# Reordering the Vector and Tensor engine work inside each attention step: softmax denominator, mask-tile construction and the last value group

A Trainium2 kernel in raw Bass, reviewed for correctness before it was run.

## The reference

~~~python
import numpy as np
import jax
import jax.numpy as jnp
def _softmax(x, axis=-1):
    return jax.nn.softmax(x, axis=axis)
def _gelu(x):
    return jax.nn.gelu(x, approximate=True)
def _silu(x):
    return jax.nn.silu(x)
def _sigmoid(x):
    return jax.nn.sigmoid(x)
def _layernorm(x, axis=-1, eps=1e-05):
    m = jnp.mean(x, axis=axis, keepdims=True)
    v = jnp.var(x, axis=axis, keepdims=True)
    return (x - m) / jnp.sqrt(v + eps)
def _scatter_add(tgt, idx, src, axis=0):
    return tgt.at[idx].add(src)
def _segment_sum(src, seg, n):
    return jax.ops.segment_sum(src, seg, n)
kernel_name = 'mk_adj_resnorm_d1_adj_r2_cd0312'
def setup_inputs(seed: int=0):
    np.random.seed(seed)
    _w = jnp.asarray
    def _rec_inputs():
        import jax
        import jax.numpy as jnp
        _gk = jax.random.key(seed)
        x = -0.000929 + 1 * jax.random.normal(jax.random.fold_in(_gk, 1), (2048, 256), jnp.float32)
        _a = jax.random.bernoulli(jax.random.fold_in(_gk, 2), 0.00390625, (2048, 2048))
        _af = _a.astype(jnp.float32)
        _af = _af * jax.random.uniform(jax.random.fold_in(_gk, 3), (2048, 2048), jnp.float32, 0.05, 5.22011)
        adj = _af
        return (x, adj)
    x, adj = _rec_inputs()
    def _L0_gnn_setup():
        import jax, jax.numpy as jnp
        import numpy as np
        N = 1024
        HID = 256
        H = 8
        key = jax.random.key(seed)
        ks = jax.random.split(key, 8)
        x = jax.random.normal(ks[0], (N, HID), dtype=jnp.float32)
        sp = jax.random.normal(ks[1], (N, N), dtype=jnp.float32)
        zero_mask = jax.random.uniform(ks[2], (N, N)) < 0.2
        spatial_encoding = jnp.where(zero_mask, 0.0, sp)
        edge_encoding = jax.random.normal(ks[3], (N, N), dtype=jnp.float32)
        s = 1.0 / np.sqrt(HID)
        Wq = jax.random.normal(ks[4], (HID, HID * H), dtype=jnp.float32) * s
        Wk = jax.random.normal(ks[5], (HID, HID * H), dtype=jnp.float32) * s
        Wv = jax.random.normal(ks[6], (HID, HID * H), dtype=jnp.float32) * s
        Wout = jax.random.normal(ks[7], (HID * H, HID), dtype=jnp.float32) * (1.0 / np.sqrt(HID * H))
        return {'x': x, 'spatial_encoding': spatial_encoding, 'edge_encoding': edge_encoding, 'Wq': Wq, 'Wk': Wk, 'Wv': Wv, 'Wout': Wout}
    _L0_gnn_all = _L0_gnn_setup()
    _L0_gnn_in = {k: v for k, v in _L0_gnn_all.items() if k in ('Wq', 'Wk', 'Wv', 'Wout')}
    del _L0_gnn_all
    return {'x': x, 'adj': adj, 'L0_gnn_Wq': _L0_gnn_in['Wq'], 'L0_gnn_Wk': _L0_gnn_in['Wk'], 'L0_gnn_Wv': _L0_gnn_in['Wv'], 'L0_gnn_Wout': _L0_gnn_in['Wout']}
def reference(x, adj, L0_gnn_Wq, L0_gnn_Wk, L0_gnn_Wv, L0_gnn_Wout):
    import jax
    import jax.numpy as jnp
    def _L0_gnn_ref(x, spatial_encoding, edge_encoding, Wq, Wk, Wv, Wout):
        import jax, jax.numpy as jnp
        import numpy as np
        N = 1024
        HID = 256
        H = 8
        n, d = x.shape
        h = Wq.shape[1] // d
        scale = d ** (-0.5)
        q = (x @ Wq).reshape(h, n, d)
        k = (x @ Wk).reshape(h, n, d)
        v = (x @ Wv).reshape(h, n, d)
        a = jnp.einsum('hnd,hmd->hnm', q, k) * scale
        a = a + spatial_encoding + edge_encoding
        mask = spatial_encoding == 0.0
        a = jnp.where(mask, -1000000.0, a)
        a = jax.nn.softmax(a, axis=-1)
        a = jnp.where(mask, 0.0, a)
        out = jnp.einsum('hnm,hmd->hnd', a, v)
        out = out.transpose(1, 0, 2).reshape(n, h * d)
        return out @ Wout
    x = _layernorm(x + _L0_gnn_ref(x, adj, adj, L0_gnn_Wq, L0_gnn_Wk, L0_gnn_Wv, L0_gnn_Wout), axis=-1)
    return x
_drawn_inputs = setup_inputs
def setup_inputs(seed=0):
    import zlib
    import numpy as np
    out = dict(_drawn_inputs(seed))
    spreads = {}
    factors = {}
    for name, (base, spread) in spreads.items():
        noise = np.random.default_rng([zlib.crc32(name.encode()), seed]).standard_normal(out[name].shape)
        drawn = base * np.exp(spread * noise) if base else spread * noise
        out[name] = jnp.asarray(drawn.astype(out[name].dtype))
    for name, factor in factors.items():
        out[name] = (out[name] * factor).astype(out[name].dtype)
    return out
~~~

## The kernel before

This version passed the check below.

~~~python
from contextlib import ExitStack
import concourse.bass as bass
from concourse import mybir
F32 = mybir.dt.float32
F32R = mybir.dt.float32r
ALU = mybir.AluOpType
ACT = mybir.ActivationFunctionType
AX_X = mybir.AxisListType.X
P = 128
BANK = 512
HI, LO = 0, 1
BIG = 2.0 ** 100
FLOOR = -1.0e6
NO_FLOOR = -(2.0 ** 120)
LOWEST = -3.0e38
EPS = 1e-5
def columns(w, c, size):
    return w.rearrange("(k p) n -> p k n", p=P)[:, :, bass.ds(c * size, size)]
def graph_attention_layernorm(nc, x, adj, wq, wk, wv, wout, out):
    N, D = x.shape
    H = wq.shape[1] // D
    C = N // (N // H)
    R = N // H
    KC = D // P
    HALVES = R // P
    TILES = C * HALVES
    BANKS = N // BANK
    TPB = BANK // P
    SCALE = float(D) ** -0.5
    assert C == H and KC == 2 and HALVES == 2 and BANKS == 4 and BANK == KC * R
    with ExitStack() as ctx:
        def sem(name):
            return ctx.enter_context(nc.semaphore(name))
        def sbuf(name, shape, dt=F32, where=ctx):
            return where.enter_context(nc.sbuf_tensor(name, shape, dt))
        def scratch(name, shape, dt):
            return nc.dram_tensor(name, shape, dt, kind="Internal").ap()
        pieces = {name: scratch(name + "_split", [H, P, 2, KC, D], F32) for name in ("xt", "wout")}
        m_dram = scratch("m_dram", [TILES, P, N], F32)
        y_acc = sbuf("y_acc", [P, TILES, D])
        ident = sbuf("ident", [P, P])
        k0 = sbuf("k0", [P, 2, KC, N], F32R)
        v0 = sbuf("v0", [P, TILES, 2, D], F32R)
        q_split = sbuf("q_split", [P, 2, KC, R], F32R)
        vt_split = sbuf("vt_split", [P, 2, KC, R], F32R)
        piece_bufs = {n: sbuf(n, [P, 2, KC, D], F32R) for n in ("w_q", "w_k", "w_v", "w_out", "xt_q", "xt_kv")}
        raw = {n: sbuf("raw_" + n, [P, KC, D]) for n in ("w_q", "w_k", "w_v")}
        m_sb = sbuf("m_sb", [P, BANKS, BANK])
        t_p = sbuf("t_p", [P, N])
        zero_mark = sbuf("zero_mark", [P, BANK], mybir.dt.uint8)
        small = sbuf("small", [P, 160])
        taken = [0]
        def part_of_small(n):
            taken[0] += n
            return small[:, taken[0] - n:taken[0]]
        bank_max = part_of_small(BANKS + 1)
        neg_max, row_sum, floor_exp, denom, rdenom = (part_of_small(1) for _ in range(5))
        chunk_count = part_of_small(BANKS)
        count = part_of_small(TILES)
        no_mask = part_of_small(TILES + 1)
        bn = part_of_small(6)
        mean_var = part_of_small(2 * TILES).rearrange("p (t s) -> p t s", s=2)
        var_eps, std, rstd, newton = (part_of_small(TILES) for _ in range(4))
        bank = [ctx.enter_context(nc.psum_tensor(f"bank{b}", [P, BANK], F32)) for b in range(8)]
        score_bank, pt_bank, y_bank, proj_bank = bank[0:4], bank[4:6], bank[6], bank[7]
        loaded = {n: sem("loaded_" + n) for n in piece_bufs}
        m_loaded = [sem(f"m_loaded{b}") for b in range(BANKS)]
        q_done, k_done, vt_done, v_done = sem("q_done"), sem("k_done"), sem("vt_done"), sem("v_done")
        q_hi, k_hi, vt_hi, v_hi = sem("q_hi"), sem("k_hi"), sem("vt_hi"), sem("v_hi")
        q_lo, k_lo, vt_lo, v_lo = sem("q_lo"), sem("k_lo"), sem("vt_lo"), sem("v_lo")
        scores_done, scored = sem("scores_done"), sem("scored")
        w_hi = {n: sem("hi_" + n) for n in raw}
        w_lo = {n: sem("lo_" + n) for n in raw}
        raw_loaded = {n: sem("loaded_raw_" + n) for n in raw}
        adj_loaded = [sem(f"adj_loaded{i}") for i in range(BANKS)]
        marked, m_chunk, counted, m_stored = sem("marked"), sem("m_chunk"), sem("counted"), sem("m_stored")
        floor_copied, max_ready, exp_done, floor_done = (sem("floor_copied"), sem("max_ready"), sem("exp_done"),
                                                         sem("floor_done"))
        denom_ready, rdenom_ready = sem("denom_ready"), sem("rdenom_ready")
        floors_ready = sem("floors_ready")
        turned, pt_hi, pt_lo = sem("turned"), sem("pt_hi"), sem("pt_lo")
        y_done, y_half, y_added = sem("y_done"), sem("y_half"), sem("y_added")
        adj_rows = adj.rearrange("(f p c) j -> c f p j", f=HALVES, c=C)
        x_tokens = x.rearrange("(f p c) e -> f p c e", f=HALVES, c=C)
        out_tokens = out.rearrange("(f p c) e -> f p c e", f=HALVES, c=C)
        y_tokens = y_acc[:].rearrange("p (c f) e -> p f c e", f=HALVES)
        TERMS = [(a, b, k) for k in range(KC) for a, b in ((HI, HI), (HI, LO), (LO, HI))]
        def project(dst, left, right):
            for o in range(2):
                for i, (a, b, k) in enumerate(TERMS):
                    mm = nc.tensor.matmul(dst[:, o * R:(o + 1) * R], left[:, a, k, o * P:(o + 1) * P],
                                          right[:, b, k, :], start=(i == 0), stop=(i == len(TERMS) - 1))
            return mm
        def scores(k_both, f, b):
            for i, (a, kk, k) in enumerate(TERMS):
                mm = nc.tensor.matmul(score_bank[b][:], q_split[:, a, k, f * P:(f + 1) * P],
                                      k_both[:, kk, k, b * BANK:(b + 1) * BANK],
                                      start=(i == 0), stop=(i == len(TERMS) - 1))
            mm.then_inc(scores_done, 1)
        def hi_of(act, done, value, dst, src, hi_sem, scale=1.0):
            act.wait_ge(done, value)
            nc.scalar.activation(dst, src, ACT.Copy, scale=scale).then_inc(hi_sem, 1)
        def exp_tile(act, value):
            act.wait_ge(max_ready, value)
            nc.scalar.activation(t_p[:], t_p[:], ACT.Exp, bias=neg_max, scale=1.0,
                                 accum_out=row_sum).then_inc(exp_done, 1)
            nc.scalar.activation(floor_exp, bank_max[:, BANKS:BANKS + 1], ACT.Exp, bias=neg_max,
                                 scale=1.0).then_inc(floor_done, 1)
        def lo_of(dve, hi_sem, value, dst, hi, src, lo_sem, scale=None):
            dve.wait_ge(hi_sem, value)
            if scale is None:
                ins = nc.vector.tensor_tensor(dst, src, hi.bitcast(F32), ALU.subtract)
            else:
                ins = nc.vector.scalar_tensor_tensor(out=dst, in0=src, scalar=scale, in1=hi.bitcast(F32),
                                                     op0=ALU.mult, op1=ALU.subtract)
            ins.then_inc(lo_sem, 1)
        def score(b, tile):
            if b == 0:
                nc.vector.tensor_scalar(bank_max[:, BANKS:BANKS + 1], no_mask[:, bass.ds(tile, 1)], FLOOR, None,
                                        ALU.add).then_inc(floor_copied, 1)
            nc.vector.tensor_tensor_reduce(out=t_p[:, b * BANK:(b + 1) * BANK], in0=score_bank[b][:],
                                           in1=m_sb[:, b, :], scale=2.0, scalar=LOWEST, op0=ALU.add,
                                           op1=ALU.max, accum_out=bank_max[:, b:b + 1]).then_inc(scored, 1)
        def row_max(dve, value, floors):
            dve.wait_ge(floor_copied, floors)
            dve.wait_ge(scored, value)
            nc.vector.tensor_reduce(neg_max, bank_max, AX_X, ALU.max, negate=True).then_inc(max_ready, 1)
        def build_chunk(dve, v, q):
            rows = BANK // C
            s4 = v * BANKS if isinstance(v, int) else dve.snap(v * BANKS)
            dve.wait_ge(adj_loaded[q], v * 16 + 16)
            if not (isinstance(v, int) and v == 0 and q == 0):
                dve.wait_ge(m_chunk, s4 + q if q else s4)
            nc.vector.tensor_scalar(zero_mark[:], adj_chunk[q][:], 0.0, None, ALU.is_equal, ALU.add,
                                    accum_out=chunk_count[:, q:q + 1]).then_inc(marked, 1)
            dve.wait_ge(marked, s4 + (q + 1))
            if q == 0 and not (isinstance(v, int) and v == 0):
                dve.wait_ge(m_stored, v * 16)
            nc.vector.scalar_tensor_tensor(
                out=m_build[:].rearrange("p (c r) -> p c r", c=C)[:, :, q * rows:(q + 1) * rows],
                in0=zero_mark[:].rearrange("p (r c) -> p c r", c=C), scalar=-BIG,
                in1=adj_chunk[q][:].rearrange("p (r c) -> p c r", c=C),
                op0=ALU.mult, op1=ALU.add).then_inc(m_chunk, 1)
            if q == BANKS - 1:
                nc.vector.tensor_reduce(count[:, bass.ds(v, 1)], chunk_count, AX_X, ALU.add).then_inc(counted, 1)
                dve.wait_ge(counted, v + 1)
                nc.vector.tensor_scalar(no_mask[:, bass.ds(v, 1)], count[:, bass.ds(v, 1)], 0.0, NO_FLOOR,
                                        ALU.is_equal, ALU.mult).then_inc(floors_ready, 1)
        def k_part(k_both, part, c):
            return k_both[:, part, :, bass.ds(c * R, R)]
        def v_part(v_both, part, c):
            return v_both[:, bass.ds(c * HALVES, HALVES), part, :]
        def halves(bank_ap):
            return bank_ap[:].rearrange("p (o r) -> p o r", o=2)
        def load(sp, buf, src):
            sp.dma_start(piece_bufs[buf][:].bitcast(F32), src).then_inc(loaded[buf], 16)
        def load_raw(sp, name, c):
            w = {"w_q": wq, "w_k": wk, "w_v": wv}[name]
            sp.dma_start(raw[name][:], columns(w, c, D)).then_inc(raw_loaded[name], 16)
        def load_adj(sp, q, c, f):
            sp.dma_start(adj_chunk[q][:], adj_rows[c, f][:, q * BANK:(q + 1) * BANK]).then_inc(adj_loaded[q], 16)
        def store_m(sp, tile):
            sp.dma_start(m_dram[tile], m_build[:]).then_inc(m_stored, 16)
        def load_m(sp, b, tile):
            sp.dma_start(m_sb[:, b, :], m_dram[tile][:, b * BANK:(b + 1) * BANK]).then_inc(m_loaded[b], 16)
        KINDS = ("xt", "wv", "wk", "wout")
        early = ExitStack()
        raw_kinds = [(n, i) for n in KINDS for i in range(2)] + [("wq", 0)]
        early_raw, adj_chunk = {}, []
        for row in range(2 * KC):
            for _ in range(N // BANK - 1):
                n, i = raw_kinds.pop(0) if raw_kinds else ("unused", len(early_raw))
                early_raw[n, i] = sbuf(f"early_{n}{i}", [P, KC, D], where=early)
            adj_chunk.append(sbuf(f"adj_chunk{row}", [P, BANK], where=early))
        out_split = sbuf("out_split", [P, 2, KC, D], F32R, where=early)
        sbuf("unused_of_v", [P, (TILES - BANKS) * 2 * D - 2 * KC * D], where=early)
        m_build = sbuf("m_build", [P, N], where=early)
        early.close()
        k1 = sbuf("k1", [P, 2, KC, N], F32R)
        v1 = sbuf("v1", [P, TILES, 2, D], F32R)
        PT_SLOTS = 2
        pt = [sbuf(f"pt_{'hl'[part]}", [P, PT_SLOTS, BANK], F32R) for part in (HI, LO)]
        EARLY_TILES = 4
        early_loaded = {key: sem("loaded_early_%s%d" % key) for key in early_raw if key[0] != "unused"}
        ident_ready, ident_filled = sem("ident_ready"), sem("ident_filled")
        y_init, no_mask_copied = sem("y_init"), sem("no_mask_copied")
        xt_turned = sem("xt_turned")
        part_hi = {"xt": sem("hi_xt"), "wout": sem("hi_wout"), "wq": w_hi["w_q"], "wk": w_hi["w_k"], "wv": w_hi["w_v"]}
        part_lo = {"xt": sem("lo_xt"), "wout": sem("lo_wout"), "wq": w_lo["w_q"], "wk": w_lo["w_k"], "wv": w_lo["w_v"]}
        part_stored = {n: sem("stored_" + n) for n in ("xt", "wout")}
        w_src = {"wk": wk, "wq": wq, "wv": wv}
        def early_piece(name, i):
            if name in w_src:
                return columns(w_src[name], i, D)
            rows = x if name == "xt" else wout
            return rows[i * KC * P:(i + 1) * KC * P, :].rearrange("(a p) e -> p a e", p=P)
        def split_buf(name, c):
            return {"wv": piece_bufs["w_v"], "wk": piece_bufs["w_k"], "wq": piece_bufs["w_q"],
                    "wout": piece_bufs["w_out"] if c == 0 else out_split,
                    "xt": piece_bufs["xt_kv"] if c == 0 else piece_bufs["xt_q"]}[name]
        xt_banks = (score_bank[1], score_bank[2])
        with nc.Block() as block:
            @block.sync
            def _(sp):
                def load_early(name, c):
                    if c >= 2:
                        sp.wait_ge(xt_turned if name == "xt" else part_lo[name], c - 1)
                    sp.dma_start(early_raw[name, c % 2][:], early_piece(name, c)).then_inc(
                        early_loaded[name, c % 2], 16)
                def store(name, c):
                    sp.wait_ge(part_lo[name], c + 1)
                    sp.dma_start(pieces[name][c], split_buf(name, c)[:].bitcast(F32)).then_inc(part_stored[name], 16)
                for name in KINDS:
                    load_early(name, 0)
                for q in range(BANKS):
                    load_adj(sp, q, 0, 0)
                for name in KINDS:
                    load_early(name, 1)
                load_early("wq", 0)
                load_raw(sp, "w_q", 1)
                load_raw(sp, "w_k", 0)
                load_raw(sp, "w_v", 0)
                for c in range(C):
                    for name in ("wv", "wk"):
                        if c + 2 < C:
                            load_early(name, c + 2)
                    store("xt", c)
                    store("wout", c)
                    for name in ("xt", "wout"):
                        if c + 2 < C:
                            load_early(name, c + 2)
                    t = c // 2
                    for q in (2 * (c % 2), 2 * (c % 2) + 1):
                        sp.wait_ge(m_chunk, t * BANKS + q + 1)
                        load_adj(sp, q, (t + 1) // 2, (t + 1) % 2)
                    if c % 2 == 1:
                        store_m(sp, t)
                    if c == 2:
                        sp.wait_ge(m_stored, 16)
                        for b in range(BANKS):
                            load_m(sp, b, 0)
                        for f in range(HALVES):
                            sp.dma_start(y_tokens[:, f], x_tokens[f]).then_inc(y_init, 16)
                sp.wait_ge(part_stored["xt"], 16 * H)
                load(sp, "xt_q", pieces["xt"][0])
                sp.wait_ge(part_stored["wout"], 16 * H)
                sp.wait_ge(v_done, C)
                load(sp, "w_out", pieces["wout"][1])
                sp.wait_ge(q_done, 1)
                load(sp, "xt_kv", pieces["xt"][1])
                for b in range(BANKS):
                    sp.wait_ge(scored, b + 1)
                    load_m(sp, b, 1)
                for n in ("xt_q", "xt_kv", "w_out"):
                    sp.wait_ge(loaded[n], 16)
                sp.wait_ge(y_init, 32)
                sp.wait_ge(m_stored, 16 * EARLY_TILES)
            @block.gpsimd
            def _(pool):
                nc.gpsimd.memset(t_p[:, 0:P], 1.0).then_inc(ident_filled, 1)
                pool.wait_ge(ident_filled, 1)
                nc.gpsimd.affine_select(out=ident[:], in_=t_p[:, 0:P], compare_op=ALU.is_equal, fill=0.0, base=0,
                                        pattern=[[-1, P]], channel_multiplier=1).then_inc(ident_ready, 1)
                def lo_piece(name, c):
                    pool.wait_ge(part_hi[name], c + 1)
                    buf = split_buf(name, c)
                    nc.gpsimd.tensor_tensor(buf[:, LO], early_raw[name, c % 2][:], buf[:, HI].bitcast(F32),
                                            ALU.subtract).then_inc(part_lo[name], 1)
                for c in range(C):
                    lo_piece("wv", c)
                    lo_piece("wk", c)
                    lo_piece("wout", c)
                    if c == 0:
                        lo_piece("wq", 0)
            @block.scalar
            def _(act):
                def hi_piece(name, c):
                    if name == "xt":
                        act.wait_ge(xt_turned, c + 1)
                        src = halves(xt_banks[c % 2])
                    else:
                        act.wait_ge(early_loaded[name, c % 2], 16 * (c // 2 + 1))
                        src = early_raw[name, c % 2][:]
                    if name in ("xt", "wout") and c >= 2:
                        act.wait_ge(part_stored[name], 16 * c)
                    if name in ("wv", "wk") and c >= 1:
                        act.wait_ge({"wv": vt_done, "wk": k_done}[name], c)
                    nc.scalar.activation(split_buf(name, c)[:, HI], src, ACT.Copy).then_inc(part_hi[name], 1)
                hi_piece("wv", 0)
                hi_piece("wk", 0)
                hi_piece("xt", 0)
                hi_piece("wout", 0)
                hi_piece("wq", 0)
                for c in range(C):
                    more = c + 1 < C
                    hi_of(act, vt_done, c + 1, vt_split[:, HI], halves(pt_bank[0]), vt_hi)
                    if more:
                        hi_piece("wv", c + 1)
                    hi_of(act, k_done, c + 1, k_part(k0, HI, c), halves(score_bank[0]), k_hi)
                    if more:
                        hi_piece("wk", c + 1)
                        hi_piece("xt", c + 1)
                    hi_of(act, v_done, c + 1, v_part(v0, HI, c), halves(proj_bank), v_hi)
                    if more:
                        hi_piece("wout", c + 1)
                hi_of(act, q_done, 1, q_split[:, HI], halves(y_bank), q_hi, SCALE / 2)
                exp_tile(act, 1)
            @block.vector
            def _(dve):
                def lo_xt(c):
                    dve.wait_ge(part_hi["xt"], c + 1)
                    buf = split_buf("xt", c)
                    nc.vector.tensor_tensor(buf[:, LO], halves(xt_banks[c % 2]), buf[:, HI].bitcast(F32),
                                            ALU.subtract).then_inc(part_lo["xt"], 1)
                lo_xt(0)
                for c in range(C):
                    lo_of(dve, vt_hi, c + 1, vt_split[:, LO], vt_split[:, HI], halves(pt_bank[0]), vt_lo)
                    build_chunk(dve, c // 2, 2 * (c % 2))
                    lo_of(dve, k_hi, c + 1, k_part(k0, LO, c), k_part(k0, HI, c), halves(score_bank[0]), k_lo)
                    if c + 1 < C:
                        lo_xt(c + 1)
                    lo_of(dve, v_hi, c + 1, v_part(v0, LO, c), v_part(v0, HI, c), halves(proj_bank), v_lo)
                    build_chunk(dve, c // 2, 2 * (c % 2) + 1)
                lo_of(dve, q_hi, 1, q_split[:, LO], q_split[:, HI], halves(y_bank), y_added, SCALE / 2)
                dve.wait_ge(floors_ready, EARLY_TILES)
                nc.vector.tensor_copy(no_mask[:, TILES:TILES + 1], no_mask[:, 0:1]).then_inc(no_mask_copied, 1)
                for b in range(BANKS):
                    dve.wait_ge(scores_done, b + 1)
                    dve.wait_ge(m_loaded[b], 16)
                    score(b, 0)
                row_max(dve, BANKS, 1)
            @block.tensor
            def _(pe):
                def turn_x(c):
                    pe.wait_ge(early_loaded["xt", c % 2], 16 * (c // 2 + 1))
                    if c >= 2:
                        pe.wait_ge(part_lo["xt"], c - 1)
                    for kc in range(KC):
                        for f in range(HALVES):
                            mm = nc.tensor.transpose(xt_banks[c % 2][:, kc * R + f * P:kc * R + (f + 1) * P],
                                                     early_raw["xt", c % 2][:, f, kc * P:(kc + 1) * P], ident[:])
                    mm.then_inc(xt_turned, 1)
                pe.wait_ge(ident_ready, 1)
                turn_x(0)
                pe.wait_ge(part_lo["xt"], 1)
                for c in range(C):
                    pe.wait_ge(part_lo["wv"], c + 1)
                    project(pt_bank[0], piece_bufs["w_v"], piece_bufs["xt_kv"]).then_inc(vt_done, 1)
                    pe.wait_ge(part_lo["wk"], c + 1)
                    if c >= 1:
                        pe.wait_ge(k_lo, c)
                    project(score_bank[0], piece_bufs["w_k"], piece_bufs["xt_kv"]).then_inc(k_done, 1)
                    if c + 1 < C:
                        turn_x(c + 1)
                    if c == 0:
                        pe.wait_ge(part_lo["wout"], 1)
                    pe.wait_ge(vt_lo, c + 1)
                    if c >= 1:
                        pe.wait_ge(v_lo, c)
                    project(proj_bank, vt_split, piece_bufs["w_out"]).then_inc(v_done, 1)
                pe.wait_ge(part_lo["wq"], 1)
                project(y_bank, piece_bufs["w_q"], piece_bufs["xt_kv"]).then_inc(q_done, 1)
                pe.wait_ge(k_lo, C)
                pe.wait_ge(part_lo["xt"], H)
                pe.wait_ge(y_added, 1)
                for b in range(BANKS):
                    scores(k0, 0, b)
        k_split, v_split = [k0, k1], [v0, v1]
        bn_ready, mv_ready, ln_var, ln_std = sem("bn_ready"), sem("mv_ready"), sem("ln_var"), sem("ln_std")
        ln_step, normed, stored = sem("ln_step"), sem("normed"), sem("stored")
        BUILD_BLOCKS = (TILES - EARLY_TILES) // HALVES
        def at(eng, value):
            return value if isinstance(value, int) else eng.snap(value)
        def heads(eng, block_steps, unroll_last=False):
            with eng.Fori(0, BUILD_BLOCKS) as c:
                block_steps(0, c, c, True, False, True)
            for c in range(BUILD_BLOCKS, C):
                block_steps(0, c, c, True, c == C - 1, False)
            with eng.Fori(0, (H - 2) // 2) as pair:
                for par in (1, 0):
                    h = eng.snap(pair * 2 + (2 - par))
                    with eng.Fori(0, C - 1) as c:
                        block_steps(par, eng.snap(h * C + c), c, True, False, False)
                    block_steps(par, eng.snap(h * C + (C - 1)), C - 1, True, True, False)
            if unroll_last:
                for c in range(C):
                    block_steps(1, (H - 1) * C + c, c, False, c == C - 1, False)
            else:
                with eng.Fori(0, C - 1) as c:
                    block_steps(1, eng.snap(c + (H - 1) * C), c, False, False, False)
                block_steps(1, H * C - 1, C - 1, False, True, False)
        with nc.Block() as block:
            @block.sync
            def _(sp):
                def block_loads(n, c, h, has_next, more_q, next_xt, final=False, builds=False, more_adj=False):
                    s4 = at(sp, n * 8)
                    closes = isinstance(c, int) and c == C - 1
                    first_head = isinstance(h, int) and h == 0
                    def tile_loads(f, middle=None):
                        first = at(sp, s4 + (4 * f + 5))
                        if first_head and isinstance(c, int) and c == C - 2:
                            sp.wait_ge(m_stored, 16 * TILES)
                        for b in range(BANKS):
                            sp.wait_ge(scored, first + b)
                            load_m(sp, b, f if closes else c * 2 + (f + 2))
                            if b == 1 and middle:
                                middle()
                    def build_loads(f):
                        v = c * 2 + (EARLY_TILES + f)
                        for q in range(BANKS):
                            sp.wait_ge(m_chunk, v * BANKS + (q + 1))
                            if more_adj or f == 0:
                                load_adj(sp, q, c + (EARLY_TILES // 2 + f), 1 - f)
                        sp.wait_ge(m_stored, v * 16)
                        store_m(sp, v)
                    def next_xt_kv():
                        if has_next and closes and next_xt:
                            sp.wait_ge(k_done, n + (C + 1))
                            sp.wait_ge(vt_done, n + (C + 1))
                            load(sp, "xt_kv", pieces["xt"][h + 2])
                    if not final:
                        tile_loads(0)
                    if more_q:
                        if isinstance(c, int) and c == C - 2:
                            sp.wait_ge(q_done, n + 2)
                            load(sp, "xt_q", pieces["xt"][h + 1])
                            sp.wait_ge(loaded["xt_q"], h * 16 + 32)
                        sp.wait_ge(w_lo["w_q"], n + 2)
                        load_raw(sp, "w_q", (c + 2) % C if isinstance(c, int) else c + 2)
                    if has_next and not closes:
                        for name in ("w_k", "w_v"):
                            sp.wait_ge(w_lo[name], n + (C + 1))
                            load_raw(sp, name, c + 1)
                    if builds:
                        build_loads(0)
                    if not final:
                        tile_loads(1, next_xt_kv)
                    if builds:
                        build_loads(1)
                    if has_next and closes and next_xt:
                        sp.wait_ge(loaded["xt_kv"], h * 16 + 32)
                        sp.wait_ge(w_lo["w_k"], n + (C + 1))
                        load_raw(sp, "w_k", 0)
                        sp.wait_ge(v_done, n + (C + 1))
                        load(sp, "w_out", pieces["wout"][h + 2])
                        sp.wait_ge(loaded["w_out"], h * 16 + 32)
                        sp.wait_ge(w_lo["w_v"], n + (C + 1))
                        load_raw(sp, "w_v", 0)
                with sp.Fori(0, BUILD_BLOCKS - 1) as c:
                    block_loads(c, c, 0, True, True, True, builds=True, more_adj=True)
                block_loads(BUILD_BLOCKS - 1, BUILD_BLOCKS - 1, 0, True, True, True, builds=True)
                for c in range(BUILD_BLOCKS, C):
                    block_loads(c, c, 0, True, True, True)
                with sp.Fori(1, H - 2) as h:
                    with sp.Fori(0, C - 2) as c:
                        block_loads(sp.snap(h * C + c), c, h, True, True, True)
                    for c in range(C - 2, C):
                        block_loads(sp.snap(h * C + c), c, h, True, True, True)
                for h, has_next in ((H - 2, True), (H - 1, False)):
                    with sp.Fori(0, C - 2) as c:
                        block_loads(sp.snap(c + h * C), c, h, has_next, True, False)
                    block_loads(h * C + C - 2, C - 2, h, has_next, has_next, False)
                    if has_next:
                        block_loads(h * C + C - 1, C - 1, h, has_next, True, False)
                for c in range(0, C, 2):
                    sp.wait_ge(normed, HALVES * (c + 2))
                    for f in range(HALVES):
                        sp.dma_start(out_tokens[f][:, c:c + 2], y_tokens[:, f, c:c + 2]).then_inc(stored, 16)
                sp.wait_ge(stored, 16 * TILES // 2)
            @block.tensor
            def _(pe):
                def turn(g):
                    for j in range(TPB):
                        mm = nc.tensor.transpose(pt_bank[g % 2][:, j * P:(j + 1) * P],
                                                 t_p[:, (TPB * g + j) * P:(TPB * g + j + 1) * P], ident[:])
                    mm.then_inc(turned, 1)
                def values(par, g):
                    for j in range(TPB):
                        v = v_split[par][:, TPB * g + j]
                        hi_v = (y_bank[:], pt[HI][:, g % PT_SLOTS, j * P:(j + 1) * P], v.rearrange("p s d -> p (s d)"))
                        lo_v = (y_bank[:, 0:D], pt[LO][:, g % PT_SLOTS, j * P:(j + 1) * P], v[:, HI])
                        if g == 0 and j == 0:
                            nc.tensor.matmul(*hi_v, start=True, stop=False)
                            mm = nc.tensor.matmul(*lo_v, start=False, stop=False)
                        else:
                            nc.tensor.matmul(*lo_v, start=False, stop=False)
                            mm = nc.tensor.matmul(*hi_v, start=False, stop=(g == BANKS - 1 and j == TPB - 1))
                    return mm
                def step(par, f, n, has_next, closes):
                    s4 = at(pe, n * 8 + 4 * f)
                    s1 = n * 2 + f
                    has_scores = has_next or not (closes and f == 1)
                    has_q = f == 0 and (has_next or not closes)
                    for g in range(BANKS):
                        if g == 0:
                            pe.wait_ge(exp_done, s1 + 1)
                        turn(g)
                        if has_scores:
                            if g == 0 and f == 1:
                                pe.wait_ge(q_lo, n + 1)
                                if closes:
                                    pe.wait_ge(k_lo, n + (C + 1))
                            pe.wait_ge(scored, s4 + (g + 1))
                            scores(k_split[1 - par if closes and f == 1 else par], 1 - f, g)
                        if g == 1:
                            pe.wait_ge(pt_lo, s4 + 1)
                            pe.wait_ge(y_added, s1 + 1)
                            if f == 0:
                                pe.wait_ge(v_lo, n + C if has_next else H * C)
                            values(par, 0)
                            if has_next and f == 1:
                                pe.wait_ge(w_lo["w_v"], n + (C + 1))
                                pe.wait_ge(k_lo, n + (C + 1))
                                project(proj_bank, piece_bufs["w_v"], piece_bufs["xt_kv"]).then_inc(vt_done, 1)
                        if g == 2:
                            pe.wait_ge(pt_lo, s4 + 2)
                            values(par, 1)
                    if has_q:
                        pe.wait_ge(w_lo["w_q"], n + 2)
                        if not has_next:
                            pe.wait_ge(q_lo, n)
                        project(proj_bank, piece_bufs["w_q"], piece_bufs["xt_q"]).then_inc(q_done, 1)
                    pe.wait_ge(pt_lo, s4 + 3)
                    values(par, 2)
                    if has_next and f == 0:
                        pe.wait_ge(w_lo["w_k"], n + (C + 1))
                        pe.wait_ge(q_lo, n + 1)
                        project(proj_bank, piece_bufs["w_k"], piece_bufs["xt_kv"]).then_inc(k_done, 1)
                    if has_next and f == 1:
                        pe.wait_ge(vt_lo, n + (C + 1))
                        project(proj_bank, vt_split, piece_bufs["w_out"]).then_inc(v_done, 1)
                    pe.wait_ge(pt_lo, s4 + 4)
                    values(par, 3).then_inc(y_done, 1)
                def block_steps(par, n, c, has_next, closes, builds):
                    for f in range(HALVES):
                        step(par, f, n, has_next, closes)
                heads(pe, block_steps)
            @block.gpsimd
            def _(pool):
                def lo_w(name, value):
                    pool.wait_ge(w_hi[name], value)
                    nc.gpsimd.tensor_tensor(piece_bufs[name][:, LO], raw[name][:], piece_bufs[name][:, HI].bitcast(F32),
                                            ALU.subtract).then_inc(w_lo[name], 1)
                def block_steps(par, n, c, has_next, closes, builds):
                    if has_next or not closes:
                        lo_w("w_q", n + 2)
                    if has_next:
                        lo_w("w_k", n + (C + 1))
                        lo_w("w_v", n + (C + 1))
                heads(pool, block_steps)
            @block.scalar
            def _(act):
                def hi_w(name, loads, used, uses):
                    act.wait_ge(raw_loaded[name], loads * 16)
                    act.wait_ge(used, uses)
                    nc.scalar.activation(piece_bufs[name][:, HI], raw[name][:], ACT.Copy).then_inc(w_hi[name], 1)
                def block_steps(par, n, c, has_next, closes, builds):
                    for f in range(HALVES):
                        s4 = at(act, n * 8 + 4 * f)
                        for g in range(BANKS):
                            hi_of(act, turned, s4 + (g + 1), pt[HI][:, g % PT_SLOTS, :], pt_bank[g % 2][:], pt_hi)
                            if f == 0:
                                if g == 0 and (has_next or not closes):
                                    hi_w("w_q", n + 1, q_done, n + 1)
                                if g == 1 and has_next:
                                    hi_w("w_k", n + 1, k_done, n + C)
                                if g == 2 and has_next:
                                    hi_w("w_v", n + 1, vt_done, n + C)
                            if g == 1 and f == 1 and has_next:
                                hi_of(act, vt_done, n + (C + 1), vt_split[:, HI], halves(proj_bank), vt_hi)
                        if f == 0 and (has_next or not closes):
                            hi_of(act, q_done, n + 2, q_split[:, HI], halves(proj_bank), q_hi, SCALE / 2)
                        if has_next or not (closes and f == 1):
                            exp_tile(act, n * 2 + (f + 2))
                        if has_next and f == 0:
                            hi_of(act, k_done, n + (C + 1), k_part(k_split[1 - par], HI, c), halves(proj_bank), k_hi)
                        if has_next and f == 1:
                            hi_of(act, v_done, n + (C + 1), v_part(v_split[1 - par], HI, c), halves(proj_bank), v_hi)
                heads(act, block_steps)
                act.wait_ge(ln_var, 1)
                nc.scalar.activation(std, var_eps, ACT.Sqrt).then_inc(ln_std, 1)
            @block.vector
            def _(dve):
                def step(par, f, n, c, has_next, closes, builds):
                    s4 = at(dve, n * 8 + 4 * f)
                    s1 = at(dve, n * 2 + f)
                    has_scores = has_next or not (closes and f == 1)
                    dve.wait_ge(exp_done, s1 + 1)
                    dve.wait_ge(floor_done, s1 + 1)
                    nc.vector.scalar_tensor_tensor(out=denom, in0=floor_exp,
                                                   scalar=count[:, bass.ds(c * HALVES + f, 1)], in1=row_sum,
                                                   op0=ALU.mult, op1=ALU.add).then_inc(denom_ready, 1)
                    dve.wait_ge(denom_ready, s1 + 1)
                    nc.vector.reciprocal(rdenom, denom).then_inc(rdenom_ready, 1)
                    for g in range(BANKS):
                        if has_scores:
                            dve.wait_ge(scores_done, s4 + (5 + g))
                            dve.wait_ge(m_loaded[g], s1 * 16 + 32)
                        lo_of(dve, pt_hi, s4 + (g + 1), pt[LO][:, g % PT_SLOTS, :], pt[HI][:, g % PT_SLOTS, :],
                              pt_bank[g % 2][:], pt_lo)
                        if has_scores:
                            score(g, c * HALVES + (f + 1))
                        if g == 1 and f == 1 and has_next:
                            lo_of(dve, vt_hi, n + (C + 1), vt_split[:, LO], vt_split[:, HI],
                                  halves(proj_bank), vt_lo)
                    if has_scores:
                        row_max(dve, s4 + 8, s1 + 2)
                    if builds:
                        v = dve.snap(c * HALVES + (f + EARLY_TILES))
                        build_chunk(dve, v, 0)
                    if f == 0 and (has_next or not closes):
                        lo_of(dve, q_hi, n + 2, q_split[:, LO], q_split[:, HI], halves(proj_bank), q_lo, SCALE / 2)
                    if has_next and f == 0:
                        lo_of(dve, k_hi, n + (C + 1), k_part(k_split[1 - par], LO, c), k_part(k_split[1 - par], HI, c),
                              halves(proj_bank), k_lo)
                    if has_next and f == 1:
                        lo_of(dve, v_hi, n + (C + 1), v_part(v_split[1 - par], LO, c), v_part(v_split[1 - par], HI, c),
                              halves(proj_bank), v_lo)
                    if builds:
                        for q in range(1, BANKS):
                            build_chunk(dve, v, q)
                    tile = c * HALVES + f
                    y = y_acc[:, tile, :] if isinstance(tile, int) else \
                        y_acc[:, bass.ds(tile, 1), :].rearrange("p a d -> p (a d)")
                    dve.wait_ge(y_done, s1 + 1)
                    dve.wait_ge(rdenom_ready, s1 + 1)
                    nc.vector.scalar_tensor_tensor(out=y, in0=y_bank[:, 0:D], scalar=rdenom, in1=y,
                                                   op0=ALU.mult, op1=ALU.add).then_inc(y_half, 1)
                    dve.wait_ge(y_half, s1 + 1)
                    nc.vector.scalar_tensor_tensor(out=y, in0=y_bank[:, D:2 * D], scalar=rdenom, in1=y,
                                                   op0=ALU.mult, op1=ALU.add).then_inc(y_added, 1)
                    if not has_next:
                        dve.wait_ge(y_added, s1 + 2)
                        nc.vector.bn_stats(bn, y).then_inc(bn_ready, 1)
                        tile = c * HALVES + f
                        dve.wait_ge(bn_ready, tile + 1)
                        nc.vector.bn_aggr(mean_var[:, tile, :], bn).then_inc(mv_ready, 1)
                def block_steps(par, n, c, has_next, closes, builds):
                    for f in range(HALVES):
                        step(par, f, n, c, has_next, closes, builds)
                heads(dve, block_steps, unroll_last=True)
                dve.wait_ge(mv_ready, TILES)
                nc.vector.tensor_scalar(var_eps, mean_var[:, :, 1], EPS, None, ALU.add).then_inc(ln_var, 1)
                dve.wait_ge(ln_std, 1)
                nc.vector.reciprocal(rstd, std).then_inc(ln_step, 1)
                dve.wait_ge(ln_step, 1)
                nc.vector.tensor_tensor(newton, rstd, rstd, ALU.mult).then_inc(ln_step, 1)
                dve.wait_ge(ln_step, 2)
                nc.vector.tensor_tensor(std, newton, var_eps, ALU.mult).then_inc(ln_step, 1)
                dve.wait_ge(ln_step, 3)
                nc.vector.tensor_scalar(newton, std, -0.5, 1.5, ALU.mult, ALU.add).then_inc(ln_step, 1)
                dve.wait_ge(ln_step, 4)
                nc.vector.tensor_tensor(var_eps, newton, rstd, ALU.mult).then_inc(ln_step, 1)
                dve.wait_ge(ln_step, 5)
                inv = var_eps
                for t in range(TILES):
                    nc.vector.tensor_scalar(y_acc[:, t, :], y_acc[:, t, :], mean_var[:, t, 0:1], inv[:, t:t + 1],
                                            ALU.subtract, ALU.mult).then_inc(normed, 1)
_INS = ["x", "adj", "L0_gnn_Wq", "L0_gnn_Wk", "L0_gnn_Wv", "L0_gnn_Wout"]
def kernel(**inputs):
    import numpy as _np
    import concourse.bacc as _bacc
    from concourse.bass_utils import run_bass_kernel_spmd as _run
    nc = _bacc.Bacc("TRN2", target_bir_lowering=False, num_devices=1)
    arrays, args = {}, []
    for name in _INS:
        a = _np.ascontiguousarray(inputs[name])
        arrays[f"in_{name}_dram"] = a
        args.append(nc.dram_tensor(f"in_{name}_dram", a.shape, mybir.dt.from_np(a.dtype), kind="ExternalInput").ap())
    args.append(nc.dram_tensor("out_0_dram", inputs["x"].shape, F32, kind="ExternalOutput").ap())
    graph_attention_layernorm(nc, *args)
    r = _run(nc, [arrays], core_ids=[0])
    return r.results[0]["out_0_dram"]
~~~

## The change

The change shortens the critical path of each attention step. On the Vector engine, the softmax denominator and its reciprocal move behind the first probability split and the first score, so the Tensor engine gets `pt_lo` sooner. The four mask-building chunks are spread over the step to fill waits. On the Tensor engine, the last group of value products in half 0 is cut in two, so that half of it runs while the key projection still waits for its operands.

~~~diff
--- before.py
+++ after.py
@@ -473,10 +473,10 @@
                     for j in range(TPB):
                         mm = nc.tensor.transpose(pt_bank[g % 2][:, j * P:(j + 1) * P],
                                                  t_p[:, (TPB * g + j) * P:(TPB * g + j + 1) * P], ident[:])
                     mm.then_inc(turned, 1)
-                def values(par, g):
-                    for j in range(TPB):
+                def values(par, g, tiles=range(TPB)):
+                    for j in tiles:
                         v = v_split[par][:, TPB * g + j]
                         hi_v = (y_bank[:], pt[HI][:, g % PT_SLOTS, j * P:(j + 1) * P], v.rearrange("p s d -> p (s d)"))
                         lo_v = (y_bank[:, 0:D], pt[LO][:, g % PT_SLOTS, j * P:(j + 1) * P], v[:, HI])
                         if g == 0 and j == 0:
@@ -521,17 +521,21 @@
                             pe.wait_ge(q_lo, n)
                         project(proj_bank, piece_bufs["w_q"], piece_bufs["xt_q"]).then_inc(q_done, 1)
                     pe.wait_ge(pt_lo, s4 + 3)
                     values(par, 2)
+                    if f == 0:
+                        pe.wait_ge(pt_lo, s4 + 4)
+                        values(par, 3, range(TPB // 2))
                     if has_next and f == 0:
                         pe.wait_ge(w_lo["w_k"], n + (C + 1))
                         pe.wait_ge(q_lo, n + 1)
                         project(proj_bank, piece_bufs["w_k"], piece_bufs["xt_kv"]).then_inc(k_done, 1)
                     if has_next and f == 1:
                         pe.wait_ge(vt_lo, n + (C + 1))
                         project(proj_bank, vt_split, piece_bufs["w_out"]).then_inc(v_done, 1)
-                    pe.wait_ge(pt_lo, s4 + 4)
-                    values(par, 3).then_inc(y_done, 1)
+                    if f == 1:
+                        pe.wait_ge(pt_lo, s4 + 4)
+                    values(par, 3, range(TPB // 2 if f == 0 else 0, TPB)).then_inc(y_done, 1)
                 def block_steps(par, n, c, has_next, closes, builds):
                     for f in range(HALVES):
                         step(par, f, n, has_next, closes)
                 heads(pe, block_steps)
@@ -584,42 +588,45 @@
                 def step(par, f, n, c, has_next, closes, builds):
                     s4 = at(dve, n * 8 + 4 * f)
                     s1 = at(dve, n * 2 + f)
                     has_scores = has_next or not (closes and f == 1)
-                    dve.wait_ge(exp_done, s1 + 1)
-                    dve.wait_ge(floor_done, s1 + 1)
-                    nc.vector.scalar_tensor_tensor(out=denom, in0=floor_exp,
-                                                   scalar=count[:, bass.ds(c * HALVES + f, 1)], in1=row_sum,
-                                                   op0=ALU.mult, op1=ALU.add).then_inc(denom_ready, 1)
-                    dve.wait_ge(denom_ready, s1 + 1)
-                    nc.vector.reciprocal(rdenom, denom).then_inc(rdenom_ready, 1)
                     for g in range(BANKS):
                         if has_scores:
                             dve.wait_ge(scores_done, s4 + (5 + g))
                             dve.wait_ge(m_loaded[g], s1 * 16 + 32)
                         lo_of(dve, pt_hi, s4 + (g + 1), pt[LO][:, g % PT_SLOTS, :], pt[HI][:, g % PT_SLOTS, :],
                               pt_bank[g % 2][:], pt_lo)
                         if has_scores:
                             score(g, c * HALVES + (f + 1))
+                        if g == 0:
+                            dve.wait_ge(exp_done, s1 + 1)
+                            dve.wait_ge(floor_done, s1 + 1)
+                            nc.vector.scalar_tensor_tensor(out=denom, in0=floor_exp,
+                                                           scalar=count[:, bass.ds(c * HALVES + f, 1)], in1=row_sum,
+                                                           op0=ALU.mult, op1=ALU.add).then_inc(denom_ready, 1)
+                            dve.wait_ge(denom_ready, s1 + 1)
+                            nc.vector.reciprocal(rdenom, denom).then_inc(rdenom_ready, 1)
+                        if builds and g == 2:
+                            v = dve.snap(c * HALVES + (f + EARLY_TILES))
+                            build_chunk(dve, v, 0)
                         if g == 1 and f == 1 and has_next:
                             lo_of(dve, vt_hi, n + (C + 1), vt_split[:, LO], vt_split[:, HI],
                                   halves(proj_bank), vt_lo)
                     if has_scores:
                         row_max(dve, s4 + 8, s1 + 2)
-                    if builds:
-                        v = dve.snap(c * HALVES + (f + EARLY_TILES))
-                        build_chunk(dve, v, 0)
                     if f == 0 and (has_next or not closes):
                         lo_of(dve, q_hi, n + 2, q_split[:, LO], q_split[:, HI], halves(proj_bank), q_lo, SCALE / 2)
+                    if builds:
+                        build_chunk(dve, v, 1)
+                        build_chunk(dve, v, 2)
                     if has_next and f == 0:
                         lo_of(dve, k_hi, n + (C + 1), k_part(k_split[1 - par], LO, c), k_part(k_split[1 - par], HI, c),
                               halves(proj_bank), k_lo)
                     if has_next and f == 1:
                         lo_of(dve, v_hi, n + (C + 1), v_part(v_split[1 - par], LO, c), v_part(v_split[1 - par], HI, c),
                               halves(proj_bank), v_lo)
                     if builds:
-                        for q in range(1, BANKS):
-                            build_chunk(dve, v, q)
+                        build_chunk(dve, v, 3)
                     tile = c * HALVES + f
                     y = y_acc[:, tile, :] if isinstance(tile, int) else \
                         y_acc[:, bass.ds(tile, 1), :].rearrange("p a d -> p (a d)")
                     dve.wait_ge(y_done, s1 + 1)
~~~

## The check

The check is the build for the chip, then a run in the instruction-level simulator with its race detector on. The run must end, and the outputs must be finite and agree with the reference within bounds. The ways it can end:

A. it passes
B. a data race: two accesses to the same memory (SBUF, PSUM or DRAM) that nothing orders, a PSUM bank conflict among them
C. a semaphore race: a wait that different increments can meet, or an increment or clear that is not ordered with a wait and can change what the wait sees
D. deadlock or hang: instructions wait on each other for ever, whether the build finds the cycle, the simulator stops, or the run times out
E. NaN or inf turns up in an output or on the way
F. wrong values: finite, but they differ from the reference by more than the check allows
G. a read of memory that was never written or still holds another tile's data, or an access out of bounds
H. the build refuses the kernel: no space, an operand or instruction that the hardware rules do not allow, or a check of the builder such as low-precision accumulation
I. the chip stops the program with an error

## The review, before the run

**Floor column of `bank_max` (least trust).** `score(0, …)` writes `bank_max[:, BANKS:BANKS + 1]`. The scalar engine reads that column in the second activation of `exp_tile`, which signals `floor_done`. Before the change, `dve.wait_ge(floor_done, s1 + 1)` stood ahead of the `g` loop and ordered the two directly. Now the g=0 score runs before that wait.

What remains is `lo_of(dve, pt_hi, s4 + (g + 1), …)`, which precedes the score. The `pt_hi` activation for step s1 comes after `exp_tile` of s1 in the scalar engine's program, with a key or value split between them. By the Trainium skill's "TensorE: Matmul & The Clock Gate", the scalar queue is strict FIFO. If a later completion covers earlier ones, `pt_hi = s4+1` proves that the floor read is finished.

The passing version already leans on that rule:
- `turn` and `project` signal only on their last matmul.
- `floors_ready` is never waited on in the second block, yet `score` reads `no_mask`. Only later Vector semaphores such as `y_half` order that pair.

No earlier scalar-engine pair depends on it, so some doubt remains.

**`neg_max`, `row_sum`, `floor_exp`.** The next `exp_tile` needs `max_ready`, which `row_max` raises at the end of the step. The denominator read is confirmed by `dve.wait_ge(denom_ready, s1 + 1)` before that. Both `exp_done` and `floor_done` are waited on at g=0, ahead of the `neg_max` write. Safe.

**`t_p`.** Score 0 overwrites bank 0 after `pt_hi`. That follows `turned`, and `turn(0)` follows `exp_done`. Safe without the early wait.

**`rdenom`, `denom`.** The previous step's `y` operations precede the denominator instruction on the same engine, and the new reciprocal still waits on its `denom_ready`, as before. The new `y` operations still wait on `rdenom_ready`. Safe.

**Split of `values(par, 3)`.** Half 0 issues j=0,1, then the key projection, then j=2,3; half 1 issues j=0..3. Every tile is covered once and in the old order. `stop` stays on g=3, j=3, and `y_done` rises once per step. The projection goes to `proj_bank`, not `y_bank`, so the open accumulation is undisturbed. Slot 1 of `pt` is rewritten only after the next step's `turn(1)`, which is later on the Tensor engine.

**Earlier wait on `pt_lo, s4 + 4`.** The Vector engine raises it at g=3, ahead of the `q_lo` that the key projection already needed. It depends on scores the Tensor engine has already issued, so there is no cycle.

**Mask chunks, counts.** For block c=0, half 0, v=4:
- `adj_loaded[0]` must reach 80; the first block issues five loads per slot.
- `m_stored` must reach 64; four stores exist.

For half 1, v=5: chunk 0 at g=2 needs `adj_loaded[0] = 96` and `m_stored = 80`. Both come from `build_loads(0)`. The sync engine gets there after the half-0 scores, the weight splits started in half 0, and `m_chunk` 17 to 20. The scores and the chunks precede half 1 on the Vector engine, and the weight splits wait for nothing of half 1.

For v=6: `m_stored = 96` comes from the previous block's `build_loads(1)`. No wait points forward.

**Chunk order.** It stays 0, 1, 2, 3, so the waits on `m_chunk` and `marked` hold. `zero_mark`, `chunk_count`, `count` and `no_mask` keep their chains. `v` is snapped at g=2 before its later uses.

**Shared SBUF.** `adj_chunk` sits on columns 1536–2047 of each `k1` row, and `m_build` on `v1` tiles 12–15. Blocks 0–5 write only columns below 1536 and tiles up to 11. Block 6 writes there after the last chunk, and after the store wait `m_stored, 16 * TILES`.

**Mask tiles in DRAM.** The sync stream is unchanged. Tile 4 is read after `m_stored` reaches 80, tile 5 after 96.

**Last step without scores.** The g=0 denominator still runs, since its condition is independent of `has_scores`.

**Numerics, shapes, space.** The operations and the accumulation order are unchanged, and no allocation is added.

A 81%, B 11%, C 2%, D 3%, E 0.5%, F 1%, G 0.5%, H 0.5%, I 0.5%

Forecast: A

## The result

The version passed the check.

## Which parts matter

Each of these was run through the same check:

- the change without its part at lines 532 to 533 (from `pe.wait_ge(pt_lo, s4 + 4)`) of the kernel before: gave wrong values ("output 0 (2048, 256): relative error 9.731e-02 (under 2e-2 is asked for); farthest at (934, 16): -0.5712717175483704 for -1.9655488729476929")
- the change without its part at lines 588 to 594 (from `dve.wait_ge(exp_done, s1 + 1)`) of the kernel before: failed with a data race ("RaceCondition: Single-core race (core 0) / WRITE(small) without proper synchronization with prior op READ(small) which is DVE instruction #86, but this WRITE is only synchronized with DVE instructions through #85. / Prior Instruction I-4703 : DVE Reciprocal wait:S[denom_ready]>=R[DVE_tmp_4691] out=[dt.float32@small_set+9:[[160, 128], [1, 1]]] in=[dt.float32@small_set+8:[[160, 128], [1, 1]]]  update:S[rdenom_ready]++1")

## Why

The change holds because every access that a moved wait protected is still covered, by that wait or by an earlier one, and each addition is paired with a removal. Two left-out-part runs show that pairing.

**The split of the last value group.** In half 0 the new code issues `values(par, 3, range(TPB // 2))`, so j = 0, 1. It ends with `range(TPB // 2 if f == 0 else 0, TPB)`, so j = 2, 3. Each product enters `y_bank` once.

Keeping the old `values(par, 3)` at lines 532 to 533 issues j = 0, 1 again in half 0, while the denominator still counts them once. That run gave "relative error 9.731e-02". The farthest row, 934, is f = 0, p = 116, c = 6 under `"(f p c) e -> f p c e"`, so it lies in half 0, the only half with the early part. The key projection between the two parts writes `proj_bank`, so the accumulation in `y_bank` stays whole.

**`denom` and `rdenom`.** In the new version the next write of `denom` comes after `dve.wait_ge(rdenom_ready, s1 + 1)`, which proves that the reciprocal has read `denom`. The next write of `rdenom` follows the wait on `denom_ready`. That semaphore is raised by a Vector instruction later than the previous `y` operations.

With the block at lines 588 to 594 also left in place, the denominator runs twice per step. No wait on the first reciprocal precedes the second write. The race report names that reciprocal, reading `small` column 8. By the order of `part_of_small`, column 8 is `denom`. The message does not name the writer, but only the denominator instruction writes that column.

**The floor column.** `score(0, …)` now overwrites `bank_max[:, BANKS:BANKS + 1]` before the `floor_done` wait. After the very first step, while `has_next` holds, the Vector engine's wait on `k_hi` or `v_hi` in the previous step already follows that step's `exp_tile` in scalar order. In the last head those splits are absent, and the wait on `pt_hi` in `lo_of` at g = 0 does the work. The race report speaks of being synchronized "through #85", so the detector lets a later completion cover earlier ones on the same engine. Moving the floor write ahead of `lo_of` would leave it unordered in the last head (not run).

**`neg_max` and `row_sum`.** `row_max` still follows the waits on `exp_done`, `floor_done` and `denom_ready`, all at g = 0. The next `exp_tile` therefore cannot overwrite `row_sum` or `floor_exp` too early.

**Mask chunk 0 at g = 2.** It now stands before the g = 3 `lo_of` that raises `pt_lo = s4 + 4`. The Tensor engine waits for that value before the key projection in half 0.
- For v = 4 the chunk needs `adj_loaded[0]` = 80 and `m_stored` = 64, both supplied by the first block.
- For v = 5 it needs 96 and 80, from `build_loads(0)`. That code waits on half-0 scores, on weight splits started in half 0, and on `m_chunk` 17 to 20.
- For v = 6 it needs 112 and 96, from the previous block's `build_loads(1)`.

None of these needs a Tensor instruction that stands after the waiting one, so no cycle forms.

**What is not settled.** No run isolates the floor column or the placement of the mask chunks. The error of the passing version is not printed, and no timing is shown.

## On a chip

The floor column in the last head rests on a later scalar-engine completion covering an earlier read. The Trainium skill's page "PSUM — Partial Sum Buffer" calls that engine's queue strict FIFO, but no chip run is shown. Whether the reordering saves time is also open, since no timing is shown.

## The review in hindsight

The forecast was right. The deciding step was to replace the removed early `floor_done` wait by the `pt_hi` wait in `lo_of` and the in-order scalar engine. The closing of the value split ("Every tile is covered once and in the old order") and of `denom` named the two places where the left-out-part runs failed.

Two arguments were thinner than the code allows. On the floor column, "What remains is `lo_of(dve, pt_hi, …)`" overlooks that the Vector engine has already waited on `k_hi` or `v_hi` while `has_next` holds. Past the very first step, the `pt_hi` wait can therefore stand alone only in the last head.

On the earlier `pt_lo` wait, "It depends on scores the Tensor engine has already issued, so there is no cycle" leaves out that `build_chunk(dve, v, 0)` at g = 2 now precedes the g = 3 `pt_lo`. In half 0 this adds no new tie to the sync engine: the key projection already waited for `q_lo`, as the review says, and `q_lo` followed chunk 0 before the change too. In half 1 the tie is new, since the last value group now waits behind chunk 0 and so behind the sync engine's loads and stores. The chunk counts in the review do close that path, but the two were not joined.

## What to carry to other kernels

When work is moved or split rather than added, check that every inserted copy has its old copy removed. One run here counted value products twice and another rewrote `denom` with nothing ordering the write after an earlier read. When a wait moves later, list every access it used to precede and check, for each, whether an earlier wait covers the same or a later instruction of the other engine. A later DMA need not serve for this, because DMAs need not complete in issue order. A same-engine rewrite may need such a wait too: the detector refused a Vector write after a Vector read that no semaphore covered.
